# A change to a kernel

A Trainium2 kernel in raw Bass. Each change is traced through the code before it is run; then its result is given, and at the end why.

## The inputs

From the reference program:

~~~python
kernel_name = 'mk_dlrm_tower_d1_rec_r8_8b07ad'
~~~

The reference program's inputs, by name, type and shape:

~~~text
dense_ctx: float32 [2048, 16]
ids: int32 [2048, 39]
tbl_0: float32 [12500, 16]
tbl_1: float32 [1250, 16]
tbl_2: float32 [125000, 16]
tbl_3: float32 [1000, 16]
tbl_4: float32 [125000, 16]
tbl_5: float32 [12500, 16]
tbl_6: float32 [12500, 16]
tbl_7: float32 [1250, 16]
tbl_8: float32 [1250, 16]
tbl_9: float32 [1000, 16]
tbl_10: float32 [1000, 16]
tbl_11: float32 [1000, 16]
tbl_12: float32 [1000, 16]
tbl_13: float32 [1250, 16]
tbl_14: float32 [1250, 16]
tbl_15: float32 [1000, 16]
tbl_16: float32 [125000, 16]
tbl_17: float32 [12500, 16]
tbl_18: float32 [1250, 16]
tbl_19: float32 [1250, 16]
tbl_20: float32 [12500, 16]
tbl_21: float32 [125000, 16]
tbl_22: float32 [125000, 16]
tbl_23: float32 [1000, 16]
tbl_24: float32 [1250, 16]
tbl_25: float32 [1000, 16]
tbl_26: float32 [1000, 16]
tbl_27: float32 [1000, 16]
tbl_28: float32 [1000, 16]
tbl_29: float32 [12500, 16]
tbl_30: float32 [12500, 16]
tbl_31: float32 [1000, 16]
tbl_32: float32 [1000, 16]
tbl_33: float32 [12500, 16]
tbl_34: float32 [125000, 16]
tbl_35: float32 [125000, 16]
tbl_36: float32 [1250, 16]
tbl_37: float32 [1000, 16]
tbl_38: float32 [125000, 16]
W_top1: float32 [272, 512]
b_top1: float32 [512]
W_top2: float32 [512, 256]
b_top2: float32 [256]
W_top3: float32 [256, 1]
L0_rec_w0: float32 [39, 39, 128]
L0_rec_w1: float32 [39, 64, 128]
L0_rec_w2: float32 [39, 64, 128]
L0_rec_b0: float32 [128]
L0_rec_b1: float32 [128]
L0_rec_b2: float32 [128]
~~~

## The kernel

This version passes the check below. Parts that the changes do not touch are left out, as marked.

~~~python
import concourse.bass as bass
from concourse import mybir
from contextlib import ExitStack
F32 = mybir.dt.float32
I32 = mybir.dt.int32
F32R = mybir.dt.float32r
ALU = mybir.AluOpType
ACT = mybir.ActivationFunctionType
AXIS = mybir.AxisListType
B, F, D, P = 2048, 39, 16, 128
S = 128
HALF = S // 2
GROUPS = B // P
CHUNKS = 4
CB = P // CHUNKS
N = CB * D
DIAG = 3
T0 = 7
R0 = DIAG * F
R0_LAST = 2 * F
TX = 20
WRAP = 20
COLS = B * D
QUAD = 4
RING = 4
SL0, SLX = -(-T0 // QUAD), TX // QUAD
SLC = SL0 + 2 * SLX
L0_FIRST = range(0, T0, QUAD)
FIRST_TILE = (0, 4, 16, 8, 12)
V, G = "VectorE", "GpSimd"
SPLITS = {0: [(0, 0, 4, V)],
          1: [(0, 0, 2, V), (1, 0, 2, G), (1, 2, 2, V), (2, 0, 2, V), (2, 3, 1, G), (3, 0, 2, G),
              (4, 0, 2, G)],
          2: [(0, 0, 2, G), (1, 0, 2, G), (2, 0, 2, G), (2, 3, 1, V), (3, 0, 2, G), (3, 2, 2, V),
              (4, 0, 2, G)]}
EARLY = {1: 5, 2: 4}
SPLITS_C = sum(len(SPLITS[n]) for n in SPLITS)
def lows(n, engine):
    return sum(who == engine for _, _, _, who in SPLITS[n])
LOWS_C = {who: sum(lows(n, who) for n in SPLITS) for who in (V, G)}
assert lows(0, G) == 0
GATHERS_AHEAD = 31
GATHERS_AT = [(range(31, F), (1, 1, 1, 5, 0)), (range(0, 10), (1, 1, 1, 5, 2)),
              (range(10, 20), (1, 1, 1, 5, 2)), (range(20, 31), (1, 1, 1, 5, 3))]
NO_GATHERS = (range(0), (0, 0, 0, 0, 0))
assert all(len(fields) == sum(at) for fields, at in GATHERS_AT)
PARTS = 6
PLACES, tile = {}, 0
for n in (1, 0, 2):
    PLACES[n] = []
    for _, _, m, _ in SPLITS[n]:
        PLACES[n].append(tile % PARTS)
        tile += m if m > 1 else 0
assert all(place + m <= PARTS for n in SPLITS for (_, _, m, _), place in zip(SPLITS[n], PLACES[n]))
SPLIT_TILES = {n: [(FIRST_TILE if n else L0_FIRST)[k] + at + i
                   for k, at, m, _ in SPLITS[n] for i in range(m) if m > 1] for n in SPLITS}
PLAIN_TILES = {n: [t for t in range(TX - 1 if n else T0) if t not in SPLIT_TILES[n]] for n in SPLITS}
W_ORDER = (1, 2, 0)
W_SPLITS = {n: len(SPLIT_TILES[n]) + (n > 0) for n in SPLITS}
X0_DIAG_DMAS, X0_PAIRS_DMAS, ST_DMAS = 2 * DIAG, 3, 4
RAW_DMAS, WEIGHT_DMAS, TOP_DMAS = 2, 3, 10
H1, H2, DENSE = 512, 256, 16
DENSE_ROWS = 2 * 32 + DENSE
BT2, WT3 = 3 + H1 // P, 3 + (H1 + H2) // P
COLUMNS = WT3 + H2 // P
NB = 512
assert CB < NB < B and len(SPLITS[0]) == 1
def top_order():
    steps = []
    for n in range(B // NB + 1):
        if n < B // NB:
            steps += [("h1", n, m) for m in range(H1 // P)]
        if n > 0:
            steps += [("h2", n - 1, m) for m in range(H2 // P)] + [("y", n - 1, 0)]
    return steps
TOP_ORDER = top_order()
TOP_STEPS = len(TOP_ORDER)
def last_h1(n):
    return TOP_ORDER.index(("h1", n, H1 // P - 1)) + 1
def build(nc, tables, ids, dense_t, w0f, w0s, w1, w2, small, wt1, wt1c, wt2, out):
    xt = nc.dram_tensor("x0_transposed", [F + WRAP, COLS], F32, kind="Internal").ap()
    sums = nc.dram_tensor("sums", [2, P, B], F32, kind="Internal").ap()
    ctx = ExitStack()
    with ctx:
        def sb(name, shape, dt=F32):
            return ctx.enter_context(nc.sbuf_tensor(name, shape, dt))
        def ps(name):
            return ctx.enter_context(nc.psum_tensor(name, [P, N], F32))
        def sem(name):
            return ctx.enter_context(nc.semaphore(name))
        x0_pairs = [sb(f"x0_pairs{i}", [P, TX, N]) for i in range(2)]
        x0_diag = sb("x0_diag", [P, T0 + 1, N])
        prod = sb("prod", [P, RING, QUAD, N])
        hi_parts = sb("hi_parts", [P, PARTS, N], F32R)
        lo_parts = sb("lo_parts", [P, PARTS, N], F32R)
        half_parts = sb("half_parts", [P, N], F32R)
        logit01 = sb("logit01", [P, NB])
        logit2 = sb("logit2", [P, NB])
        idx = sb("idx", [P, F], I32)
# ... lines 100 to 108 left out
        def early_part(first, tiles):
            return x0_pairs[1][:, first:first + 4, :].rearrange("p a n -> p (a n)")[:, 0:tiles * S]
        w0_raw, w0_swapped = early_part(0, T0)[0:R0], early_part(4, T0)[0:R0]
        w_raw = [w0_raw[:, 0:W_SPLITS[0] * S], early_part(8, W_SPLITS[1]), early_part(12, W_SPLITS[2])]
        def top_part(first, n):
            return x0_pairs[0][:, first:first + n, :].rearrange("p a n -> p (a n)")
# ... lines 115 to 122 left out
        dense_parts = hi_parts[0:DENSE_ROWS, 0:B // N].rearrange("p t n -> p (t n)")
        wt1c_parts = half_parts[0:DENSE_ROWS]
        z = [ps("z0"), ps("z1"), ps("z2")]
        turned = [ps("turned0"), ps("turned1")]
        direct01 = ps("direct01")
        xk1, xk2 = ps("xk1"), ps("xk2")
        top = [z[0], z[1], direct01, xk1, xk2, z[2]]
        swapped_in = sem("swapped_in")
        raw_in = sem("raw_in")
        w0_summed = sem("w0_summed")
# ... lines 133 to 135 left out
        top_weights_in = sem("top_weights_in")
        ident_zero = sem("ident_zero")
        ident_ready = sem("ident_ready")
        idx_in = sem("idx_in")
        waits_held = sem("waits_held")
        gathered = sem("gathered")
        turned_ready = sem("turned_ready")
        stage_ready = sem("stage_ready")
        xt_stored = sem("xt_stored")
        x0_diag_in = sem("x0_diag_in")
        x0_pairs_in = [sem(f"x0_pairs_in{i}") for i in range(2)]
        prod_ready = sem("prod_ready")
        hi_ready = sem("hi_ready")
        lo_ready = {V: sem("lo_vector_ready"), G: sem("lo_gpsimd_ready")}
        slot_free = sem("slot_free")
        xk_ready = [sem("xk1_ready"), sem("xk2_ready")]
        direct01_ready = sem("direct01_ready")
# ... lines 153 to 160 left out
        top_hi_ready = sem("top_hi_ready")
        top_lo_ready = sem("top_lo_ready")
        y_stored = sem("y_stored")
        def low_part(engine, layer, pos, at, m, place, done):
            held, rows = prod[:, pos % RING], P if layer else R0
            if m == 1:
                engine.tensor_tensor(half_parts[0:HALF], held[0:HALF, at, :],
                                     half_parts[0:HALF].bitcast(F32),
                                     ALU.subtract).then_inc(done, 1)
            else:
                engine.tensor_tensor(lo_parts[0:rows, place:place + m, :], held[0:rows, at:at + m, :],
                                     hi_parts[0:rows, place:place + m, :].bitcast(F32),
                                     ALU.subtract).then_inc(done, 1)
        def diag_band(engine, chunk, i):
            rows = slice(i * F, (i + 1) * F)
            shifted = bass.AP(tensor=chunk.tensor, offset=chunk[i:i + F].offset,
                              ap=[[COLS, F], [DIAG * COLS, T0], [1, N]])
            engine.dma_start(x0_diag[rows, 0:T0, :], shifted).then_inc(x0_diag_in, 16)
            engine.dma_start(x0_diag[rows, T0, :], chunk[0:F]).then_inc(x0_diag_in, 16)
        def pairs_half(engine, chunk, c, half):
            src = chunk[half:half + F - 1].rearrange("(t two) n -> t two n", two=2)[:, 0, :]
            engine.dma_start(x0_pairs[c % 2][half * HALF:(half + 1) * HALF, 0:TX - 1, :],
                             src.partition_broadcast(HALF)).then_inc(x0_pairs_in[c % 2], 16)
        block = ctx.enter_context(nc.Block())
        @block.sync
        def _(sp):
            sp.dma_start(w0_swapped, w0s).then_inc(swapped_in, 16)
            sp.dma_start(w0_raw, w0f).then_inc(swapped_in, 16)
            plain = [len(PLAIN_TILES[n]) for n in (1, 2)]
            for raw, w, first in zip(w_raw[1:], (w1, w2), plain):
                sp.dma_start(raw.rearrange("p (t s) -> p t s", s=S), w[:, first:]).then_inc(raw_in, 16)
            loads = [(w_plain[1][:], w1[:, 0:plain[0]]), (w_plain[2][:], w2[:, 0:plain[1]]),
                     (columns[:], small)]
# ... lines 194 to 198 left out
            def ahead(value):
                return value if isinstance(value, int) else sp.snap(value)
            def store_group(bt):
                first = ahead(bt * (P * D))
                sp.wait_ge(stage_ready, 2 * (bt + 1))
                cols = xt[:, bass.ds(first, P * D)].rearrange(
                    "f (c e n) -> f c e n", c=CHUNKS, e=2)
                for half in range(2):
                    src = stage[half:2 * F:2].rearrange("p c d b -> p c (d b)")
                    sp.dma_start(cols[0:F, :, half, :], src).then_inc(xt_stored, 16)
                    sp.dma_start(cols[F:F + WRAP, :, half, :], src[0:WRAP]).then_inc(xt_stored, 16)
            def load_chunk(bt, c):
# ... lines 211 to 221 left out
                chunk = xt[:, bass.ds(first, N)]
                for i in range(DIAG - 1):
                    diag_band(sp, chunk, i)
                if not (isinstance(bt, int) and bt == c == 0):
                    sp.wait_ge(prod_ready, slots)
                pairs_half(sp, chunk, c, 0)
                src = chunk[F - 1:F].rearrange("o n -> (o n)")
                sp.dma_start(x0_pairs[c % 2][:, TX - 1, :], src.partition_broadcast(P)
                             ).then_inc(x0_pairs_in[c % 2], 16)
            def store_window(which, bt):
                window, stored = ((window01, window01_stored), (window2, window2_stored))[which]
                cols = sums[which, :, bass.ds(ahead(bt * P), P)]
                sp.dma_start(cols, window).then_inc(stored, 16)
            def load_top():
                sp.wait_ge(prod_ready, (GROUPS * CHUNKS - 1) * SLC + SL0 + 1)
                sp.wait_ge(window01_stored, 16 * GROUPS)
                sp.wait_ge(window2_stored, 16 * GROUPS)
# ... lines 239 to 253 left out
            def group(bt, last):
                for c in range(CHUNKS):
                    if c == 0:
                        sp.wait_ge(summed01, bt * CHUNKS + 1)
                        store_window(0, bt)
                    if c == 1:
                        sp.wait_ge(summed2, bt * CHUNKS + 2)
                        store_window(1, bt)
                    if c == 2 and not last:
                        store_group(bt + 1)
                    if c < CHUNKS - 1:
                        load_chunk(bt, c + 1)
                    elif not last:
                        load_chunk(bt + 1, 0)
                    else:
                        load_top()
# ... lines 270 to 277 left out
        def _(pool):
            nc.gpsimd.memset(ident[:], 0.0).then_inc(ident_zero, 1)
            pool.wait_ge(ident_zero, 1)
            nc.gpsimd.affine_select(out=ident[:], in_=ident[:], compare_op=ALU.not_equal, fill=1.0,
                                    base=0, pattern=[[-1, P]], channel_multiplier=1
                                    ).then_inc(ident_ready, 1)
            def load_indices(bt):
                pool.dma_start(idx[:], ids[bass.ds(bt * P, P), :]).then_inc(idx_in, 16)
            def start_group(bt, first):
                pool.wait_ge(idx_in, 16 * (bt + 1))
                if not first:
                    pool.wait_ge(turned_ready, 2 * bt)
                    pool.sem_inc(waits_held, 1)
            def gather(fields):
                for f in fields:
                    nc.gpsimd.indirect_dma_start(
                        out=emb[:, f * D:(f + 1) * D], out_offset=None, in_=tables[f],
                        in_offset=bass.IndirectOffsetOnAxis(ap=idx[:, f:f + 1], axis=0),
                    ).then_inc(gathered, 16)
            def lows_of(n, chunk, done, split, pos, gathers):
                for i, (k, at, m, who) in enumerate(SPLITS[n]):
                    if who == G:
                        pool.wait_ge(hi_ready, split + i + 1)
                        if done > 0:
                            pool.wait_ge(lo_ready[G], chunk * LOWS_C[G] + done)
                        low_part(nc.gpsimd, n, pos + k, at, m, PLACES[n][i], lo_ready[G])
                        done += 1
                        gather(next(gathers, []))
                return done
            def group(bt, fields_at):
                for c in range(CHUNKS):
                    chunk = bt * CHUNKS + c
                    fields, counts = fields_at[c]
                    ends = [sum(counts[:i + 1]) for i in range(len(counts))]
                    gathers = iter([fields[end - count:end] for end, count in zip(ends, counts)])
                    if c == 1 and len(fields):
                        pool.wait_ge(gathered, 16 * (bt + 2) * F)
                        pool.sem_inc(waits_held, 1)
                        load_indices(bt + 2)
                        start_group(bt + 2, False)
                    split, pos = len(SPLITS[0]) + chunk * SPLITS_C, SL0 + c * SLC
                    done = lows_of(1, chunk, 0, split, pos, gathers)
                    split, pos = split + len(SPLITS[1]), pos + SLX
                    if not (isinstance(bt, int) and bt == GROUPS - 1 and c == CHUNKS - 1):
                        split, pos = split + len(SPLITS[0]), pos + SL0
                    lows_of(2, chunk, done, split, pos, iter([]))
                    gather(next(gathers))
            load_indices(0)
            start_group(0, True)
            gather(range(F))
            pool.wait_ge(gathered, 16 * F)
            load_indices(1)
            start_group(1, False)
            gather(range(0, GATHERS_AHEAD))
            with pool.Fori(0, GROUPS - 2) as bt:
                group(bt, GATHERS_AT)
            group(GROUPS - 2, GATHERS_AT[:1] + [NO_GATHERS] * (CHUNKS - 1))
            group(GROUPS - 1, [NO_GATHERS] * CHUNKS)
        @block.vector
        def _(dve):
            dve.sem_inc(slot_free, RING)
            nc.vector.memset(window01, 0.0).then_inc(summed01, 1)
            nc.vector.memset(window2, 0.0).then_inc(windows_zero, 1)
            dve.wait_ge(swapped_in, 32)
            split = W_SPLITS[0] * S
            nc.vector.tensor_tensor(w_raw[0], w_raw[0], w0_swapped[:, 0:split], ALU.add
                                    ).then_inc(w0_summed, 1)
            nc.vector.tensor_tensor(w_plain[0][0:R0].rearrange("p t s -> p (t s)"), w0_raw[:, split:],
                                    w0_swapped[:, split:], ALU.add).then_inc(w0_summed, 1)
            for i, n in enumerate(W_ORDER):
                rows = w_raw[n].shape[0]
                dve.wait_ge(w_hi_ready, i + 1)
                nc.vector.tensor_tensor(w_lo[n][0:rows].rearrange("p t s -> p (t s)"), w_raw[n],
                                        w_hi[n][0:rows].bitcast(F32).rearrange("p t s -> p (t s)"),
                                        ALU.subtract).then_inc(w_split, 1)
            def product(slot, pos, a, xk):
                rows, n = a.shape[0], a.shape[1]
                dve.wait_ge(slot_free, slot + 1)
                nc.vector.tensor_tensor(prod[0:rows, pos % RING, 0:n, :], a,
                                        xk.unsqueeze(1).broadcast_to([rows, n, N]),
                                        ALU.mult).then_inc(prod_ready, 1)
            def subtract(late, split):
                for n, pos, place, k, at, m, who in late:
                    if who == V:
                        dve.wait_ge(hi_ready, split + 1)
                        low_part(nc.vector, n, pos + k, at, m, place, lo_ready[V])
                    split += 1
                return split
            def splits_of(n, pos, slot):
                return [(n, pos, place, *s) for s, place in zip(SPLITS[n], PLACES[n]) if s[0] == slot]
            def products(n, copies, xk, slot, pos, late, split):
                first_tile, rows, tiles = (FIRST_TILE, P, TX) if n else (L0_FIRST, R0, T0)
                for k, first in enumerate(first_tile):
                    product(slot + k, pos + k, copies[0:rows, first:min(first + QUAD, tiles), :],
                            xk[0:rows])
                    split = subtract(late, split)
                    late = splits_of(n, pos, k)
                return late, split
            def sum01(bt, c):
                dve.wait_ge(direct01_ready, 2 * (bt * CHUNKS + c) + 2)
                if c == 0:
                    dve.wait_ge(window01_stored, 16 * (bt + 1))
                nc.vector.tensor_reduce(window01[:, c * CB:(c + 1) * CB],
                                        direct01[:].rearrange("p (d b) -> p b d", b=CB),
                                        AXIS.X, ALU.add).then_inc(summed01, 1)
            def sum2(bt, c):
                dve.wait_ge(direct2_ready, bt * CHUNKS + c + 1)
                if c == 1:
                    dve.wait_ge(window2_stored, 16 * (bt + 1))
                at = (c + CHUNKS - 1) % CHUNKS * CB
                nc.vector.tensor_reduce(window2[:, at:at + CB],
                                        z[2][:].rearrange("p (d b) -> p b d", b=CB),
                                        AXIS.X, ALU.add).then_inc(summed2, 1)
            dve.wait_ge(x0_diag_in, 16 * X0_DIAG_DMAS)
            late, split = products(0, x0_diag, x0_diag[:, T0, :], 0, 0, [], 0)
            subtract(late, split)
            nc.vector.memset(z[2][:], 0.0).then_inc(summed2, 1)
            def group(bt, last):
                for c in range(CHUNKS):
                    chunk = bt * CHUNKS + c
                    slot, pos = SL0 + chunk * SLC, SL0 + c * SLC
                    split = len(SPLITS[0]) + chunk * SPLITS_C
                    copies = x0_pairs[c % 2]
                    dve.wait_ge(x0_pairs_in[c % 2],
                                16 * X0_PAIRS_DMAS * (bt * (CHUNKS // 2) + c // 2 + 1))
                    dve.wait_ge(xk_ready[0], chunk + 1)
                    late, split = products(1, copies, xk1, slot, pos, [], split)
                    slot, pos = slot + SLX, pos + SLX
                    if not (last and c == CHUNKS - 1):
                        dve.wait_ge(x0_diag_in, 16 * X0_DIAG_DMAS * (chunk + 2))
                        late, split = products(0, x0_diag, x0_diag[:, T0, :], slot, pos,
                                                     late, split)
                        slot, pos = slot + SL0, pos + SL0
                    split = subtract(late, split)
                    sum2(bt, c)
                    dve.wait_ge(xk_ready[1], chunk + 1)
                    late = []
                    for k in range(SLX):
                        product(slot + k, pos + k, copies[:, FIRST_TILE[k]:FIRST_TILE[k] + QUAD, :],
                                xk2[:])
                        if k == 1:
                            sum01(bt, c)
                        split = subtract(late, split)
                        late = splits_of(2, pos, k)
                    split = subtract(late, split)
            with dve.Fori(0, GROUPS - 1) as bt:
                group(bt, False)
            group(GROUPS - 1, True)
            dve.wait_ge(top_hi_ready, 1)
            rows = slice(DENSE_ROWS - DENSE, DENSE_ROWS)
            nc.vector.tensor_tensor(wt1c_parts[rows], wt1c_sb[rows], wt1c_parts[rows].bitcast(F32),
                                    ALU.subtract).then_inc(top_lo_ready, 1)
            for n in range(B // NB):
                if n == 1:
                    sum2(GROUPS, 0)
                dve.wait_ge(top_hi_ready, n + 2)
                rows, cols = slice(32, 64), slice(n * NB, (n + 1) * NB)
                nc.vector.tensor_tensor(dense_parts[rows, cols], dense_sb[rows, cols],
                                        dense_parts[rows, cols].bitcast(F32),
                                        ALU.subtract).then_inc(top_lo_ready, 1)
        @block.scalar
        def _(act):
            def fill_stage(bt):
                if not (isinstance(bt, int) and bt == 0):
                    act.wait_ge(xt_stored, 16 * ST_DMAS * bt)
                for q in range(2):
                    act.wait_ge(turned_ready, 2 * bt + q + 1)
                    nc.scalar.copy(stage[0:2 * F, :, 4 * q:4 * q + 4, :].rearrange("p c d b -> p d c b"),
                                   turned[q][0:2 * F].rearrange("p (d c b) -> p d c b", d=4, c=CHUNKS)
                                   ).then_inc(stage_ready, 1)
            def round_splits(n, some, slot, pos, used_by):
                rows = P if n else R0
                for (k, at, m, _), place in list(zip(SPLITS[n], PLACES[n]))[some]:
                    act.wait_ge(prod_ready, slot + k + 1)
                    held = prod[0:rows, (pos + k) % RING]
                    if m == 1:
                        nc.scalar.copy(half_parts[:], held[:, at, :]).then_inc(hi_ready, 1)
                    else:
                        act.wait_ge(slot_free, RING + used_by[place + m - 1] + 1)
                        nc.scalar.copy(hi_parts[0:rows, place:place + m, :], held[:, at:at + m, :]
                                       ).then_inc(hi_ready, 1)
                        used_by.update({place + i: slot + k for i in range(m)})
            def hand_on(layer, xk, b, slots):
                act.wait_ge(slot_free, RING + slots)
                nc.scalar.activation(xk[0:HALF], z[layer][0:HALF], ACT.Relu, bias=b[0:HALF])
                nc.scalar.activation(xk[HALF:P], z[layer][0:HALF], ACT.Relu, bias=b[0:HALF]
                                     ).then_inc(xk_ready[layer], 1)
            def chunk_columns(bt, c):
                first = bt * (P * D) + c * N
                return xt[:, bass.ds(first if isinstance(bt, int) else act.snap(first), N)]
            def load_last_band(bt, c):
                if c == 0:
                    act.wait_ge(xt_stored, 16 * ST_DMAS * (bt + 1))
                act.wait_ge(summed2, bt * CHUNKS + c)
                diag_band(nc.scalar, chunk_columns(bt, c), DIAG - 1)
            def load_second_half(bt, c):
                if c == 0:
                    act.wait_ge(xt_stored, 16 * ST_DMAS * (bt + 1))
                pairs_half(nc.scalar, chunk_columns(bt, c), c, 1)
            def direct_0():
                nc.scalar.activation(direct01[HALF:P], z[0][HALF:P], ACT.Relu, bias=b0_sb[HALF:P]
                                     ).then_inc(direct01_ready, 1)
            def direct_2(chunk, slots):
                act.wait_ge(slot_free, RING + slots)
                act.wait_ge(summed2, chunk + 1)
                nc.scalar.activation(z[2][:], z[2][:], ACT.Relu, bias=b2_sb
                                     ).then_inc(direct2_ready, 1)
            act.wait_ge(raw_in, 16 * RAW_DMAS)
            for n in W_ORDER:
                if n == 0:
                    act.wait_ge(w0_summed, 1)
                nc.scalar.copy(w_hi[n][0:w_raw[n].shape[0]].rearrange("p t s -> p (t s)"), w_raw[n]
                               ).then_inc(w_hi_ready, 1)
            act.wait_ge(weights_in, 16 * WEIGHT_DMAS)
            fill_stage(0)
            act.wait_ge(xt_stored, 16 * ST_DMAS)
            act.wait_ge(w0_summed, 2)
            act.wait_ge(w_split, 3)
            diag_band(nc.scalar, chunk_columns(0, 0), DIAG - 1)
            pairs_half(nc.scalar, chunk_columns(0, 0), 0, 1)
            assert len(SPLITS[0]) == 1
            (k, at, m, _), = SPLITS[0]
            act.wait_ge(prod_ready, k + 1)
            nc.scalar.copy(hi_parts[0:R0, 0:m, :], prod[0:R0, k, at:at + m, :]).then_inc(hi_ready, 1)
            hand_on(0, xk1, b0_sb, SL0)
            direct_0()
            load_last_band(0, 1)
            def group(bt, last):
                before = SL0 + bt * CHUNKS * SLC
                used_by = {place + i: before - SLX + k for (k, _, m, _), place
                           in zip(SPLITS[2], PLACES[2]) if m > 1 for i in range(m)}
                for c in range(CHUNKS):
                    chunk = bt * CHUNKS + c
                    slot, pos = SL0 + chunk * SLC, SL0 + c * SLC
                    act.wait_ge(prod_ready, slot + 1)
                    if c < CHUNKS - 1:
                        load_second_half(bt, c + 1)
                    elif not last:
                        load_second_half(bt + 1, 0)
                    round_splits(1, slice(0, EARLY[1]), slot, pos, used_by)
                    direct_2(chunk, slot)
                    round_splits(1, slice(EARLY[1], None), slot, pos, used_by)
                    slot, pos = slot + SLX, pos + SLX
                    if not (last and c == CHUNKS - 1):
                        round_splits(0, slice(0, None), slot, pos, used_by)
                    hand_on(1, xk2, b1_sb, slot)
                    nc.scalar.activation(direct01[0:HALF], z[1][HALF:P], ACT.Relu, bias=b1_sb[HALF:P]
                                         ).then_inc(direct01_ready, 1)
                    if c + 2 < CHUNKS:
                        load_last_band(bt, c + 2)
                    elif not last:
                        load_last_band(bt + 1, c + 2 - CHUNKS)
                    if c == 1 and not last:
                        fill_stage(bt + 1)
                    if last and c == CHUNKS - 1:
                        round_splits(2, slice(0, None), slot, pos, used_by)
                    else:
                        slot, pos = slot + SL0, pos + SL0
                        round_splits(2, slice(0, EARLY[2]), slot, pos, used_by)
                        hand_on(0, xk1, b0_sb, slot)
                        act.wait_ge(summed01, chunk + 2)
                        direct_0()
                        round_splits(2, slice(EARLY[2], None), slot, pos, used_by)
            with act.Fori(0, GROUPS - 1) as bt:
                group(bt, False)
            group(GROUPS - 1, True)
            act.wait_ge(top_weights_in, 16 * TOP_DMAS)
            act.wait_ge(slot_free, RING + SLC * CHUNKS * GROUPS)
            nc.scalar.copy(wt1c_parts, wt1c_sb).then_inc(top_hi_ready, 1)
            for n in range(B // NB):
                cols = slice(n * NB, (n + 1) * NB)
                nc.scalar.copy(dense_parts[:, cols], dense_sb[:, cols]).then_inc(top_hi_ready, 1)
                if n == 0:
                    direct_2(GROUPS * CHUNKS, SLC * CHUNKS * GROUPS)
# ... lines 552 to 563 left out
        def _(pe):
            def transpose_group(bt):
                pe.wait_ge(gathered, 16 * F * (bt + 1))
                if not (isinstance(bt, int) and bt == 0):
                    pe.wait_ge(stage_ready, 2 * bt)
                for d in range(D // 2):
                    ins = nc.tensor.transpose(turned[d // 4][0:2 * F, d % 4 * P:(d % 4 + 1) * P],
                                              emb[:, d:F * D:D // 2], ident[:])
                    if d % 4 == 3:
                        ins.then_inc(turned_ready, 1)
            def plain_part(n, t, i, held, first, last):
                rows = P if n else R0_LAST if t + i == T0 - 1 else R0
                w = w_plain[n][0:rows, PLAIN_TILES[n].index(t + i), :]
                return nc.tensor.matmul(z[n][:], w, held[0:rows, i, :], start=first, stop=last)
# ... lines 578 to 596 left out
            def layer(n, slot, pos, lows):
                first_tile = FIRST_TILE if n else L0_FIRST
                last_slot = len(first_tile) - 1
                for k, t in enumerate(first_tile):
                    held = prod[:, (pos + k) % RING]
                    here = [s for s in zip(SPLITS[n], PLACES[n]) if s[0][0] == k]
                    places = range(QUAD if n else min(QUAD, T0 - t))
                    plain = [i for i in places
                             if not any(at <= i < at + m for (_, at, m, _), _ in here)]
                    pe.wait_ge(prod_ready, slot + k + 1)
                    for i in plain:
                        ins = plain_part(n, t, i, held, k == 0 and i == plain[0],
                                         k == last_slot and not here and i == plain[-1])
                    for i, (s, place) in enumerate(here):
                        ins = split_part(n, t, s, place, lows, False,
                                         k == last_slot and i == len(here) - 1)
                        lows[s[3]] = lows[s[3]] + 1
                    ins.then_inc(slot_free, 1)
            def layer0(slot, pos, lows):
                pe.wait_ge(prod_ready, slot + SL0)
                held = prod[:, (pos + SL0 - 1) % RING]
                t = L0_FIRST[SL0 - 1]
                for i in range(T0 - t):
                    plain_part(0, t, i, held, i == 0, False)
                s, = SPLITS[0]
                split_part(0, 0, s, PLACES[0][0], lows, False, True).then_inc(slot_free, SL0)
                lows[s[3]] = lows[s[3]] + 1
# ... lines 624 to 629 left out
            def group(bt, last):
                for c in range(CHUNKS):
                    chunk = bt * CHUNKS + c
                    slot, pos = SL0 + chunk * SLC, SL0 + c * SLC
                    lows = {V: len(SPLITS[0]) + chunk * LOWS_C[V], G: chunk * LOWS_C[G]}
                    if c == 1 and not last:
                        transpose_group(bt + 1)
                    pe.wait_ge(direct01_ready, 2 * chunk + 1)
                    layer(1, slot, pos, lows)
                    slot, pos = slot + SLX, pos + SLX
                    if not (last and c == CHUNKS - 1):
                        layer0(slot, pos, lows)
                        slot, pos = slot + SL0, pos + SL0
                    pe.wait_ge(summed2, chunk + 2)
                    layer(2, slot, pos, lows)
            with pe.Fori(0, GROUPS - 1) as bt:
                group(bt, False)
            group(GROUPS - 1, True)
            pe.wait_ge(top_weights_in, 16 * TOP_DMAS)
            pe.wait_ge(summed01, GROUPS * CHUNKS + 1)
            pe.wait_ge(summed2, GROUPS * CHUNKS + 1)
            pe.wait_ge(direct01_ready, 2 * GROUPS * CHUNKS)
            for step, (kind, n, m) in enumerate(TOP_ORDER):
                acc = top[step % len(top)]
# ... lines 654 to 675 left out
def kernel(**inputs):
# ... lines 677 to 685 left out
        t, rows = j // DIAG, slice(j % DIAG * F, (j % DIAG + 1) * F)
# ... lines 687 to 689 left out
    def by_tile(w, n):
        rows = w.reshape(F * HALF, S)
        tiles = [rows[t * P:(t + 1) * P] for t in PLAIN_TILES[n] + SPLIT_TILES[n]]
        tiles.append(np.concatenate([rows[(TX - 1) * P:]] * 2))
        return np.ascontiguousarray(np.stack(tiles, axis=1))
    def thrice(rows):
        out = np.zeros((DENSE_ROWS, rows.shape[1]), rows.dtype)
        for first in (0, 32, 64):
            out[first:first + DENSE] = rows
        return out
# ... lines 700 to 714 left out
    aps = {k: nc.dram_tensor(k, a.shape, mybir.dt.from_np(a.dtype), kind="ExternalInput").ap()
           for k, a in arrays.items()}
    out = nc.dram_tensor("out_y", (1, B), F32, kind="ExternalOutput").ap()
# ... lines 718 to 722 left out
~~~

## The check

Each version is built for the chip and then run in the instruction-level simulator with its race detector on. The run must end, and the outputs must be finite and agree with the reference within bounds. A version can fail by a data race, a semaphore race, a deadlock, NaN or inf, wrong values, a read of memory that it has not written, or a refusal by the build. The simulator fills memory that was never written with NaN and refuses most reads of bytes that still belong to an earlier tile. The race detector takes semaphore waits and drains, with what follows from them, as order. Queue order serves between TensorE's matmuls and transposes, except in the row-tile case below; on another engine it does not order a compute instruction's write after an earlier compute instruction's read, whatever the distance. It also counts as data races, when nothing orders them, two engines on one PSUM bank and 32-partition quadrant, reads included; two matmuls from different row tiles of one tiling mode into one bank and quadrant; and two Pool instructions in which different Q7 cores both read or both write the same 16 partitions, the cores being counted from each operand's start partition. A wait on an engine's compute instruction covers its earlier compute instructions. Most reads of SBUF or PSUM bytes last written under another tensor's name are refused, padding included.

## Change 1, to the kernel above

~~~diff
--- before.py
+++ after.py
@@ -29,26 +29,25 @@
 FIRST_TILE = (0, 4, 16, 8, 12)
 V, G = "VectorE", "GpSimd"
 SPLITS = {0: [(0, 0, 4, V)],
-          1: [(0, 0, 2, V), (1, 0, 2, G), (1, 2, 2, V), (2, 0, 2, V), (2, 3, 1, G), (3, 0, 2, G),
-              (4, 0, 2, G)],
-          2: [(0, 0, 2, G), (1, 0, 2, G), (2, 0, 2, G), (2, 3, 1, V), (3, 0, 2, G), (3, 2, 2, V),
+          1: [(0, 0, 2, G), (1, 0, 2, G), (2, 0, 2, V), (2, 3, 1, V), (3, 0, 2, V), (4, 0, 2, V)],
+          2: [(0, 0, 2, G), (1, 0, 2, G), (2, 0, 2, G), (2, 3, 1, G), (3, 0, 2, G), (3, 2, 2, G),
               (4, 0, 2, G)]}
 EARLY = {1: 5, 2: 4}
 SPLITS_C = sum(len(SPLITS[n]) for n in SPLITS)
 def lows(n, engine):
     return sum(who == engine for _, _, _, who in SPLITS[n])
 LOWS_C = {who: sum(lows(n, who) for n in SPLITS) for who in (V, G)}
-assert lows(0, G) == 0
-GATHERS_AHEAD = 31
-GATHERS_AT = [(range(31, F), (1, 1, 1, 5, 0)), (range(0, 10), (1, 1, 1, 5, 2)),
-              (range(10, 20), (1, 1, 1, 5, 2)), (range(20, 31), (1, 1, 1, 5, 3))]
-NO_GATHERS = (range(0), (0, 0, 0, 0, 0))
-assert all(len(fields) == sum(at) for fields, at in GATHERS_AT)
+COPIES_C = lows(1, V)
+assert lows(0, G) == lows(2, V) == 0
+GATHERS_AHEAD = 20
+GATHERS_AT = [range(20, 30), range(30, F), range(0, 10), range(10, 20)]
 PARTS = 6
 PLACES, tile = {}, 0
 for n in (1, 0, 2):
     PLACES[n] = []
     for _, _, m, _ in SPLITS[n]:
+        if tile % PARTS + m > PARTS:
+            tile = 0
         PLACES[n].append(tile % PARTS)
         tile += m if m > 1 else 0
 assert all(place + m <= PARTS for n in SPLITS for (_, _, m, _), place in zip(SPLITS[n], PLACES[n]))
@@ -123,9 +122,11 @@
         dense_parts = hi_parts[0:DENSE_ROWS, 0:B // N].rearrange("p t n -> p (t n)")
         wt1c_parts = half_parts[0:DENSE_ROWS]
         z = [ps("z0"), ps("z1"), ps("z2")]
-        turned = [ps("turned0"), ps("turned1")]
+        hi_copy = ctx.enter_context(nc.psum_tensor("hi_copy", [P, 2, N], F32))
+        turned = [hi_copy[:, 0, :], hi_copy[:, 1, :]]
         direct01 = ps("direct01")
         xk1, xk2 = ps("xk1"), ps("xk2")
+        xk0 = xk2
         top = [z[0], z[1], direct01, xk1, xk2, z[2]]
         swapped_in = sem("swapped_in")
         raw_in = sem("raw_in")
@@ -136,6 +137,7 @@
         top_weights_in = sem("top_weights_in")
         ident_zero = sem("ident_zero")
         ident_ready = sem("ident_ready")
+        first_idx_in = sem("first_idx_in")
         idx_in = sem("idx_in")
         waits_held = sem("waits_held")
         gathered = sem("gathered")
@@ -146,6 +148,8 @@
         x0_pairs_in = [sem(f"x0_pairs_in{i}") for i in range(2)]
         prod_ready = sem("prod_ready")
         hi_ready = sem("hi_ready")
+        hi_copied = sem("hi_copied")
+        xk0_ready = sem("xk0_ready")
         lo_ready = {V: sem("lo_vector_ready"), G: sem("lo_gpsimd_ready")}
         slot_free = sem("slot_free")
         xk_ready = [sem("xk1_ready"), sem("xk2_ready")]
@@ -161,16 +165,17 @@
         top_hi_ready = sem("top_hi_ready")
         top_lo_ready = sem("top_lo_ready")
         y_stored = sem("y_stored")
-        def low_part(engine, layer, pos, at, m, place, done):
+        def low_part(engine, layer, pos, at, m, place, copy, done):
             held, rows = prod[:, pos % RING], P if layer else R0
             if m == 1:
-                engine.tensor_tensor(half_parts[0:HALF], held[0:HALF, at, :],
-                                     half_parts[0:HALF].bitcast(F32),
+                hi = direct01[0:HALF] if copy else half_parts[0:HALF].bitcast(F32)
+                engine.tensor_tensor(half_parts[0:HALF], held[0:HALF, at, :], hi,
                                      ALU.subtract).then_inc(done, 1)
             else:
+                hi = (hi_copy[0:rows, 0:m, :] if copy else
+                      hi_parts[0:rows, place:place + m, :].bitcast(F32))
                 engine.tensor_tensor(lo_parts[0:rows, place:place + m, :], held[0:rows, at:at + m, :],
-                                     hi_parts[0:rows, place:place + m, :].bitcast(F32),
-                                     ALU.subtract).then_inc(done, 1)
+                                     hi, ALU.subtract).then_inc(done, 1)
         def diag_band(engine, chunk, i):
             rows = slice(i * F, (i + 1) * F)
             shifted = bass.AP(tensor=chunk.tensor, offset=chunk[i:i + F].offset,
@@ -184,6 +189,7 @@
         block = ctx.enter_context(nc.Block())
         @block.sync
         def _(sp):
+            sp.dma_start(idx[:], ids[0:P, :]).then_inc(first_idx_in, 16)
             sp.dma_start(w0_swapped, w0s).then_inc(swapped_in, 16)
             sp.dma_start(w0_raw, w0f).then_inc(swapped_in, 16)
             plain = [len(PLAIN_TILES[n]) for n in (1, 2)]
@@ -222,7 +228,9 @@
                 chunk = xt[:, bass.ds(first, N)]
                 for i in range(DIAG - 1):
                     diag_band(sp, chunk, i)
-                if not (isinstance(bt, int) and bt == c == 0):
+                if isinstance(bt, int) and bt == c == 0:
+                    sp.wait_ge(x0_diag_in, 16 * X0_DIAG_DMAS)
+                else:
                     sp.wait_ge(prod_ready, slots)
                 pairs_half(sp, chunk, c, 0)
                 src = chunk[F - 1:F].rearrange("o n -> (o n)")
@@ -284,8 +292,10 @@
             def load_indices(bt):
                 pool.dma_start(idx[:], ids[bass.ds(bt * P, P), :]).then_inc(idx_in, 16)
             def start_group(bt, first):
-                pool.wait_ge(idx_in, 16 * (bt + 1))
-                if not first:
+                if first:
+                    pool.wait_ge(first_idx_in, 16)
+                else:
+                    pool.wait_ge(idx_in, 16 * bt)
                     pool.wait_ge(turned_ready, 2 * bt)
                     pool.sem_inc(waits_held, 1)
             def gather(fields):
@@ -294,35 +304,31 @@
                         out=emb[:, f * D:(f + 1) * D], out_offset=None, in_=tables[f],
                         in_offset=bass.IndirectOffsetOnAxis(ap=idx[:, f:f + 1], axis=0),
                     ).then_inc(gathered, 16)
-            def lows_of(n, chunk, done, split, pos, gathers):
+            def lows_of(n, chunk, done, split, pos):
                 for i, (k, at, m, who) in enumerate(SPLITS[n]):
                     if who == G:
                         pool.wait_ge(hi_ready, split + i + 1)
                         if done > 0:
                             pool.wait_ge(lo_ready[G], chunk * LOWS_C[G] + done)
-                        low_part(nc.gpsimd, n, pos + k, at, m, PLACES[n][i], lo_ready[G])
+                        low_part(nc.gpsimd, n, pos + k, at, m, PLACES[n][i], False, lo_ready[G])
                         done += 1
-                        gather(next(gathers, []))
                 return done
             def group(bt, fields_at):
                 for c in range(CHUNKS):
                     chunk = bt * CHUNKS + c
-                    fields, counts = fields_at[c]
-                    ends = [sum(counts[:i + 1]) for i in range(len(counts))]
-                    gathers = iter([fields[end - count:end] for end, count in zip(ends, counts)])
-                    if c == 1 and len(fields):
+                    split, pos = len(SPLITS[0]) + chunk * SPLITS_C, SL0 + c * SLC
+                    done = lows_of(1, chunk, 0, split, pos)
+                    if c == 2 and len(fields_at[c]):
+                        start_group(bt + 2, False)
+                    gather(fields_at[c])
+                    split, pos = split + len(SPLITS[1]), pos + SLX
+                    if not (isinstance(bt, int) and bt == GROUPS - 1 and c == CHUNKS - 1):
+                        split, pos = split + len(SPLITS[0]), pos + SL0
+                    lows_of(2, chunk, done, split, pos)
+                    if c == 1 and len(fields_at[2]):
                         pool.wait_ge(gathered, 16 * (bt + 2) * F)
                         pool.sem_inc(waits_held, 1)
                         load_indices(bt + 2)
-                        start_group(bt + 2, False)
-                    split, pos = len(SPLITS[0]) + chunk * SPLITS_C, SL0 + c * SLC
-                    done = lows_of(1, chunk, 0, split, pos, gathers)
-                    split, pos = split + len(SPLITS[1]), pos + SLX
-                    if not (isinstance(bt, int) and bt == GROUPS - 1 and c == CHUNKS - 1):
-                        split, pos = split + len(SPLITS[0]), pos + SL0
-                    lows_of(2, chunk, done, split, pos, iter([]))
-                    gather(next(gathers))
-            load_indices(0)
             start_group(0, True)
             gather(range(F))
             pool.wait_ge(gathered, 16 * F)
@@ -331,8 +337,8 @@
             gather(range(0, GATHERS_AHEAD))
             with pool.Fori(0, GROUPS - 2) as bt:
                 group(bt, GATHERS_AT)
-            group(GROUPS - 2, GATHERS_AT[:1] + [NO_GATHERS] * (CHUNKS - 1))
-            group(GROUPS - 1, [NO_GATHERS] * CHUNKS)
+            group(GROUPS - 2, GATHERS_AT[:2] + [range(0)] * 2)
+            group(GROUPS - 1, [range(0)] * CHUNKS)
         @block.vector
         def _(dve):
             dve.sem_inc(slot_free, RING)
@@ -357,21 +363,30 @@
                                         xk.unsqueeze(1).broadcast_to([rows, n, N]),
                                         ALU.mult).then_inc(prod_ready, 1)
             def subtract(late, split):
-                for n, pos, place, k, at, m, who in late:
+                for n, pos, copy, place, k, at, m, who in late:
                     if who == V:
-                        dve.wait_ge(hi_ready, split + 1)
-                        low_part(nc.vector, n, pos + k, at, m, place, lo_ready[V])
+                        if copy is None:
+                            dve.wait_ge(hi_ready, split + 1)
+                        else:
+                            dve.wait_ge(hi_copied, copy + 1)
+                        low_part(nc.vector, n, pos + k, at, m, place, copy is not None, lo_ready[V])
                     split += 1
                 return split
-            def splits_of(n, pos, slot):
-                return [(n, pos, place, *s) for s, place in zip(SPLITS[n], PLACES[n]) if s[0] == slot]
-            def products(n, copies, xk, slot, pos, late, split):
+            def splits_of(n, pos, slot, chunk):
+                copies, here = 0, []
+                for s, place in zip(SPLITS[n], PLACES[n]):
+                    copy = chunk * COPIES_C + copies if n == 1 else None
+                    copies += s[3] == V
+                    if s[0] == slot:
+                        here.append((n, pos, copy, place, *s))
+                return here
+            def products(n, copies, xk, slot, pos, late, split, chunk):
                 first_tile, rows, tiles = (FIRST_TILE, P, TX) if n else (L0_FIRST, R0, T0)
                 for k, first in enumerate(first_tile):
                     product(slot + k, pos + k, copies[0:rows, first:min(first + QUAD, tiles), :],
                             xk[0:rows])
                     split = subtract(late, split)
-                    late = splits_of(n, pos, k)
+                    late = splits_of(n, pos, k, chunk)
                 return late, split
             def sum01(bt, c):
                 dve.wait_ge(direct01_ready, 2 * (bt * CHUNKS + c) + 2)
@@ -388,8 +403,8 @@
                 nc.vector.tensor_reduce(window2[:, at:at + CB],
                                         z[2][:].rearrange("p (d b) -> p b d", b=CB),
                                         AXIS.X, ALU.add).then_inc(summed2, 1)
-            dve.wait_ge(x0_diag_in, 16 * X0_DIAG_DMAS)
-            late, split = products(0, x0_diag, x0_diag[:, T0, :], 0, 0, [], 0)
+            dve.wait_ge(xk0_ready, 1)
+            late, split = products(0, x0_diag, xk0, 0, 0, [], 0, 0)
             subtract(late, split)
             nc.vector.memset(z[2][:], 0.0).then_inc(summed2, 1)
             def group(bt, last):
@@ -401,25 +416,20 @@
                     dve.wait_ge(x0_pairs_in[c % 2],
                                 16 * X0_PAIRS_DMAS * (bt * (CHUNKS // 2) + c // 2 + 1))
                     dve.wait_ge(xk_ready[0], chunk + 1)
-                    late, split = products(1, copies, xk1, slot, pos, [], split)
+                    late, split = products(1, copies, xk1, slot, pos, [], split, chunk)
                     slot, pos = slot + SLX, pos + SLX
                     if not (last and c == CHUNKS - 1):
-                        dve.wait_ge(x0_diag_in, 16 * X0_DIAG_DMAS * (chunk + 2))
-                        late, split = products(0, x0_diag, x0_diag[:, T0, :], slot, pos,
-                                                     late, split)
+                        dve.wait_ge(xk0_ready, chunk + 2)
+                        late, split = products(0, x0_diag, xk0, slot, pos, late, split, chunk)
                         slot, pos = slot + SL0, pos + SL0
                     split = subtract(late, split)
                     sum2(bt, c)
                     dve.wait_ge(xk_ready[1], chunk + 1)
-                    late = []
                     for k in range(SLX):
                         product(slot + k, pos + k, copies[:, FIRST_TILE[k]:FIRST_TILE[k] + QUAD, :],
                                 xk2[:])
                         if k == 1:
                             sum01(bt, c)
-                        split = subtract(late, split)
-                        late = splits_of(2, pos, k)
-                    split = subtract(late, split)
             with dve.Fori(0, GROUPS - 1) as bt:
                 group(bt, False)
             group(GROUPS - 1, True)
@@ -443,11 +453,11 @@
                 for q in range(2):
                     act.wait_ge(turned_ready, 2 * bt + q + 1)
                     nc.scalar.copy(stage[0:2 * F, :, 4 * q:4 * q + 4, :].rearrange("p c d b -> p d c b"),
-                                   turned[q][0:2 * F].rearrange("p (d c b) -> p d c b", d=4, c=CHUNKS)
+                                   turned[q][0:2 * F, :].rearrange("p (d c b) -> p d c b", d=4, c=CHUNKS)
                                    ).then_inc(stage_ready, 1)
-            def round_splits(n, some, slot, pos, used_by):
+            def round_splits(n, some, slot, pos, used_by, chunk):
                 rows = P if n else R0
-                for (k, at, m, _), place in list(zip(SPLITS[n], PLACES[n]))[some]:
+                for i, ((k, at, m, who), place) in list(enumerate(zip(SPLITS[n], PLACES[n])))[some]:
                     act.wait_ge(prod_ready, slot + k + 1)
                     held = prod[0:rows, (pos + k) % RING]
                     if m == 1:
@@ -457,6 +467,18 @@
                         nc.scalar.copy(hi_parts[0:rows, place:place + m, :], held[:, at:at + m, :]
                                        ).then_inc(hi_ready, 1)
                         used_by.update({place + i: slot + k for i in range(m)})
+                    if n == 1 and who == V:
+                        copies = [s for s in SPLITS[1][0:i] if s[3] == V]
+                        if m == 1:
+                            nc.scalar.copy(direct01[0:HALF].bitcast(F32R), held[0:HALF, at, :]
+                                           ).then_inc(hi_copied, 1)
+                        else:
+                            if any(s[2] == m for s in copies):
+                                last = max(j for j, s in enumerate(copies) if s[2] == m)
+                                act.wait_ge(lo_ready[V],
+                                            len(SPLITS[0]) + chunk * LOWS_C[V] + last + 1)
+                            nc.scalar.copy(hi_copy[:, 0:m, :].bitcast(F32R), held[:, at:at + m, :]
+                                           ).then_inc(hi_copied, 1)
             def hand_on(layer, xk, b, slots):
                 act.wait_ge(slot_free, RING + slots)
                 nc.scalar.activation(xk[0:HALF], z[layer][0:HALF], ACT.Relu, bias=b[0:HALF])
@@ -474,6 +496,9 @@
                 if c == 0:
                     act.wait_ge(xt_stored, 16 * ST_DMAS * (bt + 1))
                 pairs_half(nc.scalar, chunk_columns(bt, c), c, 1)
+            def copy_xk0(chunk):
+                act.wait_ge(x0_diag_in, 16 * X0_DIAG_DMAS * (chunk + 1))
+                nc.scalar.copy(xk0[0:R0], x0_diag[0:R0, T0, :]).then_inc(xk0_ready, 1)
             def direct_0():
                 nc.scalar.activation(direct01[HALF:P], z[0][HALF:P], ACT.Relu, bias=b0_sb[HALF:P]
                                      ).then_inc(direct01_ready, 1)
@@ -494,6 +519,7 @@
             act.wait_ge(w0_summed, 2)
             act.wait_ge(w_split, 3)
             diag_band(nc.scalar, chunk_columns(0, 0), DIAG - 1)
+            copy_xk0(0)
             pairs_half(nc.scalar, chunk_columns(0, 0), 0, 1)
             assert len(SPLITS[0]) == 1
             (k, at, m, _), = SPLITS[0]
@@ -510,16 +536,21 @@
                     chunk = bt * CHUNKS + c
                     slot, pos = SL0 + chunk * SLC, SL0 + c * SLC
                     act.wait_ge(prod_ready, slot + 1)
+                    if c == 2 and not last:
+                        act.wait_ge(stage_ready, 2 * (bt + 2))
                     if c < CHUNKS - 1:
                         load_second_half(bt, c + 1)
                     elif not last:
                         load_second_half(bt + 1, 0)
-                    round_splits(1, slice(0, EARLY[1]), slot, pos, used_by)
+                    round_splits(1, slice(0, EARLY[1]), slot, pos, used_by, chunk)
                     direct_2(chunk, slot)
-                    round_splits(1, slice(EARLY[1], None), slot, pos, used_by)
+                    if not (last and c == CHUNKS - 1):
+                        copy_xk0(chunk + 1)
+                    round_splits(1, slice(EARLY[1], None), slot, pos, used_by, chunk)
                     slot, pos = slot + SLX, pos + SLX
                     if not (last and c == CHUNKS - 1):
-                        round_splits(0, slice(0, None), slot, pos, used_by)
+                        round_splits(0, slice(0, None), slot, pos, used_by, chunk)
+                        act.wait_ge(prod_ready, slot + SL0)
                     hand_on(1, xk2, b1_sb, slot)
                     nc.scalar.activation(direct01[0:HALF], z[1][HALF:P], ACT.Relu, bias=b1_sb[HALF:P]
                                          ).then_inc(direct01_ready, 1)
@@ -527,17 +558,17 @@
                         load_last_band(bt, c + 2)
                     elif not last:
                         load_last_band(bt + 1, c + 2 - CHUNKS)
-                    if c == 1 and not last:
-                        fill_stage(bt + 1)
                     if last and c == CHUNKS - 1:
-                        round_splits(2, slice(0, None), slot, pos, used_by)
+                        round_splits(2, slice(0, None), slot, pos, used_by, chunk)
                     else:
                         slot, pos = slot + SL0, pos + SL0
-                        round_splits(2, slice(0, EARLY[2]), slot, pos, used_by)
+                        round_splits(2, slice(0, EARLY[2]), slot, pos, used_by, chunk)
                         hand_on(0, xk1, b0_sb, slot)
                         act.wait_ge(summed01, chunk + 2)
                         direct_0()
-                        round_splits(2, slice(EARLY[2], None), slot, pos, used_by)
+                        round_splits(2, slice(EARLY[2], None), slot, pos, used_by, chunk)
+                    if c == 1 and not last:
+                        fill_stage(bt + 1)
             with act.Fori(0, GROUPS - 1) as bt:
                 group(bt, False)
             group(GROUPS - 1, True)
@@ -632,14 +663,14 @@
                     chunk = bt * CHUNKS + c
                     slot, pos = SL0 + chunk * SLC, SL0 + c * SLC
                     lows = {V: len(SPLITS[0]) + chunk * LOWS_C[V], G: chunk * LOWS_C[G]}
-                    if c == 1 and not last:
-                        transpose_group(bt + 1)
                     pe.wait_ge(direct01_ready, 2 * chunk + 1)
                     layer(1, slot, pos, lows)
                     slot, pos = slot + SLX, pos + SLX
                     if not (last and c == CHUNKS - 1):
                         layer0(slot, pos, lows)
                         slot, pos = slot + SL0, pos + SL0
+                    if c == 1 and not last:
+                        transpose_group(bt + 1)
                     pe.wait_ge(summed2, chunk + 2)
                     layer(2, slot, pos, lows)
             with pe.Fori(0, GROUPS - 1) as bt:
~~~

### Trace

1. The diff, hunk by hunk.
- `SPLITS`: layer 1 loses `(1, 2, 2, V)`; owners change; layer 2 becomes all GpSimd. `COPIES_C` and the `PLACES` wrap are new; `GATHERS_AT` is changed.
- PSUM: `hi_copy` [P, 2, N] replaces `turned0/1`; `xk0 = xk2`.
- New semaphores: `first_idx_in`, `hi_copied`, `xk0_ready`.
- `low_part` may take hi from `direct01` or `hi_copy`.
- SP loads the first `idx` and waits `x0_diag_in` once in `load_chunk(0, 0)`.
- Pool: gathers move after the layer 1 lows, index load to the end of c=1, `start_group` to c=2.
- VectorE: waits `hi_copied`; layer 0 reads `xk0`; layer 2 subtracts removed.
- ScalarE: second copy, `copy_xk0`, `prod_ready` and `stage_ready` waits, `fill_stage` at the end of c=1.
- TensorE: transposes move behind `layer0`.

2. Constants. T0=7 gives SL0=2, SLX=5, SLC=12. `SPLITS_C` = 1+6+7 = 14; `LOWS_C` = V 5, G 9; `COPIES_C` = 4; both asserts hold. Places in order 1, 0, 2: layer 1 gets 0, 2, 4, 0 (m=1, unused), 0, 2, leaving tile 10. Layer 0, m=4, sees 4+4>6 and resets to place 0. Layer 2 gets 4, 0, 2, 4 (unused), 4, 0, 2. The place assert holds. Split weights of layer 1 fall by 2 tiles in hi and in lo while plain grows by 2, so SBUF shrinks. PSUM: z0-z2, direct01, xk1, xk2 and two for `hi_copy` make 8 banks, exactly full.

3. Does `used_by` cover every reuse? At bt=0, before=2, so place 0 belongs to slot 2-5+3=0 and waits `slot_free` 5; `layer0` raises 4 to 6 in one step, so the start-up split is finished. Layer 0 takes `used_by[3]` = layer 1 k=4, the latest of its four places. Layer 2 index 0 takes place 5 from layer 1 k=2; indices 4, 5, 6 take places of its own k=0, 1, 2. Each names the last reader.

4. `half_parts`: ScalarE waits only `prod_ready`. Uses fall at offsets 2 and 9 of a 12-slot chunk, then 14. The gaps are 7 and 5; in the last chunk 5. A product waits for the slot four back to be free, so the earlier reader is done.

5. `hi_copied` numbering. ScalarE copies for indices 2, 3, 4, 5, giving chunk*4+1..4. `splits_of` counts V entries before each split: 0, 1, 2, 3, plus 1 at the wait. They agree. The hi write precedes the copy on ScalarE, so the check's rule that a wait covers earlier instructions covers the in-place overwrite of `half_parts`.

6. Is `hi_copy` overwritten under VectorE? Index 4 waits `lo_ready[V]` 1+5*chunk+1, the subtract of index 2; index 5 waits +3, that of index 4. Index 2 of the next chunk follows `hand_on(1, ...)`, which waited for all layer 1 slots. TensorE's wait on lows lies in `split_part`, partly left out; its `lows` start at 1+5*chunk, matching the order. Bank conflicts of ScalarE writes with VectorE reads close on these same waits.

7. Cycle at index 4? ScalarE has signalled the copies of 2 and 3. VectorE issues product k=3, then subtracts both. Product k=3 needs only earlier layers free. Index 5: VectorE subtracts index 4 after product k=4, before its `xk0_ready` wait. ScalarE runs `copy_xk0(chunk + 1)` before index 5, so layer 0's first product is released, then index 5 is subtracted. No cycle.

8. `direct01[0:HALF]` as scratch. The old reader is `sum01(chunk-1)`; ScalarE waited `summed01` at chunk+1 in the preceding chunk before `direct_0`. The next write, from z[1], comes behind `hand_on(1, ...)`, thus behind the half-tile low. `direct_0` touches only quadrants 2 and 3, and the PSUM page of the Trainium skill places collisions per bank and 32-partition quadrant.

9. `xk0` in the xk2 bank. `copy_xk0(chunk+1)` stands after `direct_2(chunk, slot)`, whose `slot_free` RING+slot means every layer 2 product of the previous chunk was consumed, so VectorE's xk2 reads ended. Afterwards `act.wait_ge(prod_ready, slot + SL0)` precedes the rewrite as xk2. In the last chunk neither copy nor wait occurs. Rows 0:117 are written and `xk[0:rows]` reads 117.

10. `x0_diag` itself: its row T0 is now read by ScalarE. The band for chunk m waits `summed2` m, produced by `sum2` of chunk m-2, after the layer 0 products of chunk m-1, which waited `xk0_ready` m. SP's matching wait in `load_chunk` is left out. The sixth count 96 for chunk 0 uses four SP DMAs and two ScalarE DMAs. SP's new wait could hang only if ScalarE needed something SP issues later; ScalarE needs weights and `xt_stored`, and weights must precede `fill_stage(0)`, hence `store_group(0)`. Chunk 1's ScalarE increments come after ScalarE's own wait for 96, so they cannot stand in for chunk 0's.

11. Transposes in `hi_copy`. TensorE at c=1 has finished layers 1 and 0, so all copy reads ended. ScalarE reads them in `fill_stage(bt+1)`, then writes `hi_copy` at c=2. Queue order would not order that write after the read, but `act.wait_ge(stage_ready, 2 * (bt + 2))` does: group 0 waits 4, counts 1-2 from stage 0 and 3-4 from stage 1. At start-up the wait on `xt_stored` 64 follows SP's wait for `stage_ready` 2. In the last group no transpose exists.

12. Gathers. Start-up loads 39 of group 0, 20 of group 1. Group bt adds 10 at c=0 and 9 at c=1, making 39*(bt+2). These are issued before `lows_of(2)`, so TensorE's transpose wait is met before layer 2 needs lows. At c=1 Pool waits exactly that total, then loads `idx`; `idx_in` is 16*(bt+2), which `start_group(bt + 2)` asks for at c=2. Its `turned_ready` 2*(bt+2) is met by TensorE at c=1, protecting `emb`. Group 14 finishes group 15's fields and loads nothing; group 15 gathers nothing. SP's first `idx` is ordered by `first_idx_in`.

13. SP at c=2 waits stage data that ScalarE finishes at the end of c=1; `copy_xk0` for chunk 3 follows in c=2. `xt_stored` for chunk 0 of the next group is awaited only at c=2 and c=3. The end of c=1 needs layer 2 slots k=0..4, none of which needs `fill_stage`.

14. Operands: GpSimd always gets copy False, so no PSUM. VectorE takes one PSUM tensor per instruction, as the PSUM page allows. ScalarE writes a 4-byte dtype. GpSimd operands all start at partition 0, so cores match, and later lows wait for `lo_ready[G]`. VectorE's layer 0 split number is 1+14*chunk+6, plus 1 at the wait, which matches ScalarE's order.

15. Forecast: no fault emerges from the printed lines. The riskiest new access is ScalarE writing `hi_copy` at c=2 over transposes it just read; the `stage_ready` wait closes it. Some risk remains in the unseen `load_chunk` and `split_part` lines and in the F32R writes to PSUM. A pass is expected.

Verdict before the run: it passes the check (chance of passing: 82 in 100).

### Result

The version passed the check. It also gave the right result on a Trainium2 chip.

## Why change 1 passed

A near version failed with a data race:

~~~text
RaceCondition: Single-core race (core 0)
WRITE(hi_copy) without proper synchronization with prior op READ(hi_copy) which is Activation instruction #74, but this WRITE is only synchronized with Activation instructions through #73.
Prior Instruction I-2010 : ACT TensorCopy wait:S[turned_ready]>=R[Activation_tmp_2007] out=[dt.float32@stage_set:[[1024, 78], [32, 4], [256, 4], [1, 32]]] in=[dt.float32@hi_copy_set:[[1024, 78], [1, 512]]]  update:S[stage_ready]++1
Current Instruction I-2042 : ACT TensorCopy out=[dt.float32r@hi_copy_set:[[1024, 128], [1, 1024]]] in=[dt.float32@prod_set:[[8192, 128], [1, 1024]]]  update:S[hi_copied]++1
~~~

From that version to this one:

~~~diff
--- before.py
+++ after.py
@@ -537,4 +537,6 @@
                     slot, pos = SL0 + chunk * SLC, SL0 + c * SLC
                     act.wait_ge(prod_ready, slot + 1)
+                    if c == 2 and not last:
+                        act.wait_ge(stage_ready, 2 * (bt + 2))
                     if c < CHUNKS - 1:
                         load_second_half(bt, c + 1)
~~~

The easiest place to break is `hi_copy`, which now serves both as the transpose target and as the copy that VectorE subtracts. At the end of c=1 `fill_stage(bt + 1)` reads `turned[q]`. At c=2 ScalarE writes `hi_copy[:, 0:m, :]` for the first layer 1 split owned by VectorE.

The check states the deciding rule: outside TensorE, queue order does not order a compute instruction's write after an earlier compute instruction's read. `act.wait_ge(stage_ready, 2 * (bt + 2))` supplies that order. `fill_stage` adds 2 per group, so group 0 waits for 4, the end of stage 1's second copy.

The near version lacks only this wait. Its message names the pair: a read of 78 partitions by 512 elements that increments `stage_ready`, and a write of 128 by 1024 that increments `hi_copied`. 78 is `2 * F`. A later printed wait of ScalarE that would cover the read is the `x0_diag_in` wait in `copy_xk0(chunk + 1)`, because SP issues those bands after `store_group(bt + 1)` has waited for `stage_ready`; at c=2 it comes after this write.

Before the change `turned0` and `turned1` were separate. ScalarE only read them, and TensorE rewrote them after waiting on `stage_ready`.

The trace in hindsight. Step 11 decided it: it found the read followed by the c=2 write, said that queue order does not serve, and closed it with the right wait and counts. 

Steps 6, 8 and 11 lean on TensorE's wait for lows in `split_part`, whose body is not printed at all (step 6 calls it partly left out), and step 10 on SP's wait in `load_chunk`, which is partly left out. The simulator pass settles these for the checker, along with the build's acceptance of F32R writes to PSUM. The chip run separately showed the right result; it does not by itself prove each ordering.

To carry over. When PSUM banks that one engine reads are merged with a buffer that the same engine writes, look for a semaphore wait that covers the last read, or an explicit drain, between that read and its next write, because ScalarE's queue order does not count for that pair under this check.
